# Rebalancing engine work and pulling batch-norm and layer-norm steps earlier in a two-layer graph attention kernel

A Trainium2 kernel in Tile, reviewed for correctness before it was run.

## The reference

~~~python
import numpy as np
import jax
import jax.numpy as jnp
def _softmax(x, axis=-1):
    return jax.nn.softmax(x, axis=axis)
def _gelu(x):
    return jax.nn.gelu(x, approximate=True)
def _silu(x):
    return jax.nn.silu(x)
def _sigmoid(x):
    return jax.nn.sigmoid(x)
def _layernorm(x, axis=-1, eps=1e-5):
    m = jnp.mean(x, axis=axis, keepdims=True)
    v = jnp.var(x, axis=axis, keepdims=True)
    return (x - m) / jnp.sqrt(v + eps)
def _scatter_add(tgt, idx, src, axis=0):
    return tgt.at[idx].add(src)
def _segment_sum(src, seg, n):
    return jax.ops.segment_sum(src, seg, n)
kernel_name = 'mk_adj_preln_d2_adj_512_a88942'
def setup_inputs(seed: int = 0):
    np.random.seed(seed)
    _w = jnp.asarray
    def _rec_inputs():
        import jax
        import jax.numpy as jnp
        _gk = jax.random.key(seed)
        x = -0.001003 + 1 * jax.random.normal(jax.random.fold_in(_gk, 1), (4096, 512), jnp.float32)
        _w = (1.0 + jnp.arange(4096, dtype=jnp.float32)) ** -0.5
        _w = _w / _w.mean()
        _pij = jnp.clip(0.0078125 * _w[:, None] * _w[None, :], 0.0, 1.0)
        _a = jax.random.uniform(jax.random.fold_in(_gk, 2), (4096, 4096)) < _pij
        _a = jnp.logical_or(_a, jnp.eye(4096, dtype=bool))
        _af = _a.astype(jnp.float32)
        adj = _af
        return x, adj
    x, adj = _rec_inputs()
    def _L0_gnn_setup():
        import jax, jax.numpy as jnp
        import numpy as np
        N, F, H = (3072, 512, 4)
        D = F // H
        ALPHA = 0.5
        EPS = 1e-06
        def _batchnorm(x, gamma, beta):
            m = jnp.mean(x, axis=0)
            v = jnp.var(x, axis=0)
            return (x - m) * jax.lax.rsqrt(v + EPS) * gamma + beta
        def _masked_softmax(scores, mask):
            s = jnp.where(mask, scores, -jnp.inf)
            att = jax.nn.softmax(s, axis=-1)
            return jnp.where(mask, att, 0.0)
        def _mlp_block(x, Wm, bm, g, b):
            h = jax.nn.elu(x @ Wm.T + bm) + x
            return _batchnorm(h, g, b)
        key = jax.random.key(seed)
        ks = jax.random.split(key, 12)
        X = jax.random.normal(ks[0], (N, F), dtype=jnp.float32)
        eye = jnp.eye(N, dtype=jnp.float32)
        local = (jax.random.uniform(ks[1], (N, N)) < 32.0 / N).astype(jnp.float32)
        local = jnp.clip(local + eye, 0.0, 1.0)
        longr = (jax.random.uniform(ks[2], (N, N)) < 16.0 / N).astype(jnp.float32)
        longr = jnp.clip(longr + eye, 0.0, 1.0)
        W = jax.random.normal(ks[3], (H, D, D), dtype=jnp.float32) * 0.1
        V = jax.random.normal(ks[4], (H, 2, D, 1), dtype=jnp.float32) * 0.1
        return {'X': X, 'local_pattern': local, 'long_range_pattern': longr, 'W': W, 'V': V, 'enc_bn_gamma': jnp.ones((F,), jnp.float32), 'enc_bn_beta': jnp.zeros((F,), jnp.float32), 'enc_mlp_W': jax.random.normal(ks[5], (F, F), dtype=jnp.float32) * 0.02, 'enc_mlp_b': jnp.zeros((F,), jnp.float32), 'enc_mlp_bn_gamma': jnp.ones((F,), jnp.float32), 'enc_mlp_bn_beta': jnp.zeros((F,), jnp.float32), 'dec_mlp_W': jax.random.normal(ks[6], (F, F), dtype=jnp.float32) * 0.02, 'dec_mlp_b': jnp.zeros((F,), jnp.float32), 'dec_mlp_bn_gamma': jnp.ones((F,), jnp.float32), 'dec_mlp_bn_beta': jnp.zeros((F,), jnp.float32)}
    _L0_gnn_all = _L0_gnn_setup()
    _L0_gnn_in = {k: v for k, v in _L0_gnn_all.items() if k in ('W', 'V', 'enc_bn_gamma', 'enc_bn_beta', 'enc_mlp_W', 'enc_mlp_b', 'enc_mlp_bn_gamma', 'enc_mlp_bn_beta', 'dec_mlp_W', 'dec_mlp_b', 'dec_mlp_bn_gamma', 'dec_mlp_bn_beta', )}
    del _L0_gnn_all
    def _L1_gnn_setup():
        import jax, jax.numpy as jnp
        import numpy as np
        N, F, H, FO = (4096, 512, 4, 128)
        NEG_INF = -10000000000.0
        LRELU_ALPHA = 0.2
        key = jax.random.key(seed)
        k_x, k_a, k_w, k_as, k_an = jax.random.split(key, 5)
        X = jax.random.normal(k_x, (N, F), dtype=jnp.float32)
        A = (jax.random.uniform(k_a, (N, N)) < 0.01).astype(jnp.float32)
        A = jnp.minimum(A + jnp.eye(N, dtype=jnp.float32), 1.0)
        W = jax.random.normal(k_w, (H, F, FO), dtype=jnp.float32) * 0.05
        b = jnp.zeros((H, FO), dtype=jnp.float32)
        a_self = jax.random.normal(k_as, (H, FO), dtype=jnp.float32) * 0.05
        a_neigh = jax.random.normal(k_an, (H, FO), dtype=jnp.float32) * 0.05
        return {'X': X, 'A': A, 'W': W, 'b': b, 'a_self': a_self, 'a_neigh': a_neigh}
    _L1_gnn_all = _L1_gnn_setup()
    _L1_gnn_in = {k: v for k, v in _L1_gnn_all.items() if k in ('W', 'b', 'a_self', 'a_neigh', )}
    del _L1_gnn_all
    return {
        "x": x,
        "adj": adj,
        "L0_gnn_W": _L0_gnn_in["W"],
        "L0_gnn_V": _L0_gnn_in["V"],
        "L0_gnn_enc_bn_gamma": _L0_gnn_in["enc_bn_gamma"],
        "L0_gnn_enc_bn_beta": _L0_gnn_in["enc_bn_beta"],
        "L0_gnn_enc_mlp_W": _L0_gnn_in["enc_mlp_W"],
        "L0_gnn_enc_mlp_b": _L0_gnn_in["enc_mlp_b"],
        "L0_gnn_enc_mlp_bn_gamma": _L0_gnn_in["enc_mlp_bn_gamma"],
        "L0_gnn_enc_mlp_bn_beta": _L0_gnn_in["enc_mlp_bn_beta"],
        "L0_gnn_dec_mlp_W": _L0_gnn_in["dec_mlp_W"],
        "L0_gnn_dec_mlp_b": _L0_gnn_in["dec_mlp_b"],
        "L0_gnn_dec_mlp_bn_gamma": _L0_gnn_in["dec_mlp_bn_gamma"],
        "L0_gnn_dec_mlp_bn_beta": _L0_gnn_in["dec_mlp_bn_beta"],
        "L1_gnn_W": _L1_gnn_in["W"],
        "L1_gnn_b": _L1_gnn_in["b"],
        "L1_gnn_a_self": _L1_gnn_in["a_self"],
        "L1_gnn_a_neigh": _L1_gnn_in["a_neigh"],
    }
def reference(x, adj, L0_gnn_W, L0_gnn_V, L0_gnn_enc_bn_gamma, L0_gnn_enc_bn_beta, L0_gnn_enc_mlp_W, L0_gnn_enc_mlp_b, L0_gnn_enc_mlp_bn_gamma, L0_gnn_enc_mlp_bn_beta, L0_gnn_dec_mlp_W, L0_gnn_dec_mlp_b, L0_gnn_dec_mlp_bn_gamma, L0_gnn_dec_mlp_bn_beta, L1_gnn_W, L1_gnn_b, L1_gnn_a_self, L1_gnn_a_neigh):
    import jax
    import jax.numpy as jnp
    def _L0_gnn_ref(X, local_pattern, long_range_pattern, W, V, enc_bn_gamma, enc_bn_beta, enc_mlp_W, enc_mlp_b, enc_mlp_bn_gamma, enc_mlp_bn_beta, dec_mlp_W, dec_mlp_b, dec_mlp_bn_gamma, dec_mlp_bn_beta):
        import jax, jax.numpy as jnp
        import numpy as np
        N, F, H = (3072, 512, 4)
        D = F // H
        ALPHA = 0.5
        EPS = 1e-06
        def _batchnorm(x, gamma, beta):
            m = jnp.mean(x, axis=0)
            v = jnp.var(x, axis=0)
            return (x - m) * jax.lax.rsqrt(v + EPS) * gamma + beta
        def _masked_softmax(scores, mask):
            s = jnp.where(mask, scores, -jnp.inf)
            att = jax.nn.softmax(s, axis=-1)
            return jnp.where(mask, att, 0.0)
        def _mlp_block(x, Wm, bm, g, b):
            h = jax.nn.elu(x @ Wm.T + bm) + x
            return _batchnorm(h, g, b)
        n = X.shape[0]
        Xh = X.reshape(n, H, D).transpose(1, 0, 2)
        Xw = jnp.einsum('hnd,hde->hne', Xh, W)
        f1 = jnp.einsum('hnd,hd->hn', Xw, V[:, 0, :, 0])
        f2 = jnp.einsum('hnd,hd->hn', Xw, V[:, 1, :, 0])
        sig = jax.nn.sigmoid(f1[:, :, None] + f2[:, None, :])
        lmask = (local_pattern != 0)[None]
        gmask = (long_range_pattern != 0)[None]
        local_att = _masked_softmax(local_pattern[None] * sig, lmask)
        long_att = _masked_softmax(long_range_pattern[None] * sig, gmask)
        att = ALPHA * long_att + (1.0 - ALPHA) * local_att
        Xa = jnp.einsum('hij,hjd->hid', att, Xw)
        Xc = Xa.transpose(1, 0, 2).reshape(n, F)
        Xn = _batchnorm(Xc, enc_bn_gamma, enc_bn_beta)
        emb = _mlp_block(Xn, enc_mlp_W, enc_mlp_b, enc_mlp_bn_gamma, enc_mlp_bn_beta)
        Yh = emb.reshape(n, H, D).transpose(1, 0, 2)
        Y = jnp.einsum('hij,hjd->hid', att, Yh)
        Y = jnp.einsum('hnd,hed->hne', Y, W)
        Yc = Y.transpose(1, 0, 2).reshape(n, F)
        Yc = jax.nn.elu(Yc)
        out = _mlp_block(Yc, dec_mlp_W, dec_mlp_b, dec_mlp_bn_gamma, dec_mlp_bn_beta)
        return out
    def _L1_gnn_ref(X, A, W, b, a_self, a_neigh):
        import jax, jax.numpy as jnp
        import numpy as np
        N, F, H, FO = (4096, 512, 4, 128)
        NEG_INF = -10000000000.0
        LRELU_ALPHA = 0.2
        feats = jnp.einsum('nf,hfo->hno', X, W)
        e_s = jnp.einsum('hno,ho->hn', feats, a_self)
        e_n = jnp.einsum('hno,ho->hn', feats, a_neigh)
        logits = e_s[:, :, None] + e_n[:, None, :]
        logits = jnp.where(logits > 0, logits, LRELU_ALPHA * logits)
        logits = logits + NEG_INF * (1.0 - A)[None, :, :]
        attn = jax.nn.softmax(logits, axis=-1)
        out = jnp.einsum('hnm,hmo->hno', attn, feats)
        out = out + b[:, None, :]
        out = jnp.transpose(out, (1, 0, 2)).reshape(X.shape[0], -1)
        return jax.nn.relu(out)
    h = jnp.maximum(_layernorm(x, axis=-1), 0.0)
    x = x + _L0_gnn_ref(h, adj, adj, L0_gnn_W, L0_gnn_V, L0_gnn_enc_bn_gamma, L0_gnn_enc_bn_beta, L0_gnn_enc_mlp_W, L0_gnn_enc_mlp_b, L0_gnn_enc_mlp_bn_gamma, L0_gnn_enc_mlp_bn_beta, L0_gnn_dec_mlp_W, L0_gnn_dec_mlp_b, L0_gnn_dec_mlp_bn_gamma, L0_gnn_dec_mlp_bn_beta)
    h = jnp.maximum(_layernorm(x, axis=-1), 0.0)
    x = x + _L1_gnn_ref(h, adj, L1_gnn_W, L1_gnn_b, L1_gnn_a_self, L1_gnn_a_neigh)
    return x
~~~

## The kernel before

This version passed the check below.

~~~python
from contextlib import ExitStack
import concourse.bass as bass
import concourse.tile as tile
from concourse import mybir
from concourse.masks import make_identity
from concourse._compat import with_exitstack
FP = mybir.dt.float32
U8 = mybir.dt.uint8
AF = mybir.ActivationFunctionType
ALU = mybir.AluOpType
AX = mybir.AxisListType
PSUM = bass.MemoryType.PSUM
DRAM = bass.MemoryType.DRAM
N, F, H, D, P = 4096, 512, 4, 128, 128
IB = 512
NIB = N // IB
NJ = N // P
C = IB // P
TB = 2048
NTB = N // TB
SB = TB // IB
MG = 8
DX = D + 2
BN_EPS = 1e-6
LN_EPS = 1e-5
TINY = 1e-30
G_MAX = 75.0
ENC_FIRST = (), (5, 6, 8, 9, 19, 20, 21, 22)
ENC = (1, 4, 6, 9, 12, 14, 17, 20, 22, 24), (10, 11, 13, 15)
GAT = (1, 3, 5, 7, 9, 11, 13, 15, 17, 19, 21, 24), (10, 12)
ONES = 4
EP = 2
VECS = [
    "enc_bn_gamma", "enc_bn_beta", "enc_mlp_b", "enc_mlp_bn_gamma", "enc_mlp_bn_beta",
    "dec_mlp_b", "dec_mlp_bn_gamma", "dec_mlp_bn_beta", "b",
]
@with_exitstack
def kernel_body(ctx, tc, x, xT, adjT, w0, w0T, v0, wencT, wdecT, vecs, w1, w1T, a1, outT):
    nc = tc.nc
    consts = ctx.enter_context(tc.tile_pool(name="consts", bufs=1))
    dram = ctx.enter_context(tc.tile_pool(name="dram", bufs=1, space=DRAM))
    psum = ctx.enter_context(tc.tile_pool(name="psum", bufs=7, space=PSUM))
    psum1 = ctx.enter_context(tc.tile_pool(name="psum1", bufs=1, space=PSUM))
    big = ctx.enter_context(tc.tile_pool(name="big", bufs=1))
    R = [big.tile([P, N], FP, name=f"R{i}") for i in range(5)]
    w = big.tile([P, C, F], FP, name="w")
    def nodes(r, ib):
        return r[:, ib * IB:(ib + 1) * IB]
    def block(r, j):
        return r[:, j * D:(j + 1) * D]
    def bank():
        return psum.tile([P, IB], FP, name="ps")
    def bank1():
        return psum1.tile([P, IB], FP, name="den")
    ident = consts.tile([P, P], FP, name="ident")
    make_identity(nc, ident)
    ones = consts.tile([P, P], FP, name="ones")
    nc.gpsimd.memset(ones, 1.0)
    w0Ts = consts.tile([P, H, D], FP, name="w0Ts")
    nc.scalar.dma_start(w0Ts, w0T)
    vec = consts.tile([P, len(VECS), 4], FP, name="vec")
    nc.scalar.dma_start(vec, vecs)
    def vec_of(name):
        return vec[:, VECS.index(name), :]
    score = consts.tile([P, NIB, 2, H, C], FP, name="score")
    jcol = consts.tile([P, NIB, H, C], FP, name="jcol")
    jcol2 = consts.tile([P, NIB, H, C], FP, name="jcol2")
    nq = consts.tile([P, NIB, H, C], FP, name="nq")
    def column(t, j, h):
        return t[:, j // C, h, j % C:j % C + 1]
    def scores_of(ib, c, k):
        return score[:, ib, :, 2 * k:2 * k + 2, c].rearrange("p s h -> p h s")
    wa = consts.tile([P, C, H, 2], FP, name="wa")
    ssum = consts.tile([P, H], FP, name="ssum")
    mbc = consts.tile([P, H], FP, name="mbc")
    st_att = consts.tile([P, C, NIB, 6], FP, name="st_att")
    st_mlp = consts.tile([P, C, NIB, 6], FP, name="st_mlp")
    coefs = consts.tile([P, 4, C], FP, name="coefs")
    bias = consts.tile([P, C], FP, name="bias")
    rows = [dram.tile([H, IB], FP, name=f"rows{i}") for i in range(NIB)]
    rows1 = [dram.tile([H, IB], FP, name=f"rows1_{i}") for i in range(NIB)]
    dens = [[dram.tile([SB, IB], FP, name=f"dens{h}_{t}") for t in range(NTB)] for h in range(H)]
    rinvs = [[dram.tile([1, TB], FP, name=f"rinvs{h}_{t}") for t in range(NTB)] for h in range(H)]
    ekeep = [[[dram.tile([P, TB], FP, name=f"ekeep{h}_{t}_{k}") for k in range(NJ // 4)] for t in range(NTB)]
             for h in range(H)]
    dacc = [[dram.tile([P, TB], FP, name=f"dacc{n}_{k}") for k in range(2)] for n in range(2)]
    masks = [[dram.tile([MG * P, TB], U8, name=f"mask{t}_{g}") for g in range(NJ // MG)] for t in range(NTB)]
    def everywhere(d, row, lo, n):
        return bass.AP(tensor=d.tensor, offset=d.offset + row * d.shape[-1] + lo, ap=[[0, P], [1, n]])
    def rsqrt(dst, var, eps):
        nc.vector.tensor_scalar_add(dst, var, eps)
        nc.scalar.activation(dst, dst, AF.Sqrt)
        nc.vector.reciprocal(dst, dst)
    def bn_coefs(st, gamma, beta, a, b, lo, hi):
        mv = consts.tile([P, C, 2], FP, name="bmv", bufs=2)
        for fb in range(lo, hi):
            nc.vector.bn_aggr(mv[:, fb, :], st[:, fb].rearrange("p c s -> p (c s)"))
        a, b, mv = a[:, lo:hi], b[:, lo:hi], mv[:, lo:hi]
        rsqrt(a, mv[:, :, 1], BN_EPS)
        nc.vector.tensor_mul(a, a, vec_of(gamma)[:, lo:hi])
        nc.vector.tensor_mul(b, mv[:, :, 0], a)
        nc.vector.tensor_sub(b, vec_of(beta)[:, lo:hi], b)
    def heads_of(pv):
        return pv[:, 0:2 * DX].rearrange("p (h x) -> p h x", x=DX)
    def store_rows(work, dst, ib):
        pr = bank1()
        nc.tensor.transpose(pr[0:H * C, 0:P], score[:, ib, 0].rearrange("p h c -> p (h c)"), ident)
        fr = work.tile([H * C, P], FP, name="fr")
        nc.vector.tensor_copy(fr, pr[0:H * C, 0:P])
        return nc.sync.dma_start(dst.rearrange("h (c p) -> (h c) p", p=P), fr)
    def load_row(rowb, rowsd, h, tb):
        for s in range(SB):
            nc.sync.dma_start(rowb[:, s * IB:(s + 1) * IB], everywhere(rowsd[tb * SB + s], h, 0, IB))
        return rowb
    def attention(what, keep, pools, weights, values, rowsd, out, finish, ebufs, modes=None, invert=None,
                  kept=None, rowprep=None, sums=None, halfway=None, row0=None):
        spool, made = pools, 0
        if invert is not None:
            acc = spool.tile([P, TB], FP, name="acc") if sums is None else sums
        def weight_tile():
            nonlocal made
            made += 1
            if made % (EP + ebufs) < EP:
                return keep.tile([P, TB], FP, name="e", tag="ek", bufs=EP)
            return spool.tile([P, TB], FP, name="e", bufs=ebufs)
        def denominators(h, tb, den):
            dsb = spool.tile([P, IB], FP, name="dsb")
            nc.scalar.copy(dsb, den)
            nc.gpsimd.dma_start(dens[h][tb], dsb[0:P:32, :])
            dcol = spool.tile([P, TB // P], FP, name="dcol", bufs=2)
            nc.gpsimd.dma_start(dcol, dens[h][tb].rearrange("s (q k) -> (s q) k", k=TB // P))
            return dcol
        def invert_them(h, tb, dcol):
            nc.vector.tensor_scalar(dcol, dcol, invert[0], None, invert[1])
            nc.vector.reciprocal(dcol, dcol)
            nc.gpsimd.dma_start(rinvs[h][tb].rearrange("o (p k) -> (o p) k", k=TB // P), dcol)
        def spread(h, tb, s):
            rb = spool.tile([P, IB], FP, name="rb", bufs=2)
            nc.gpsimd.dma_start(rb, everywhere(rinvs[h][tb], 0, s * IB, IB))
            return rb
        def at(j, f):
            later.setdefault(j, []).append(f)
        def ending(h, tb, outs):
            rbs = {}
            for s, o in enumerate(outs):
                at(4 + 3 * s, lambda s=s: rbs.update({s: spread(h, tb, s)}))
                for k, f in enumerate(finish):
                    at(6 + 3 * s + 2 * k, lambda f=f, s=s, o=o: f(spool, h, tb, s, o, rbs[s], False))
        later = {}
        for h in range(H):
            for tb in range(NTB):
                last = (h, tb) == (H - 1, NTB - 1)
                moved, by_ones = modes(h * NTB + tb) if modes is not None else ((), ())
                if row0 is not None and h + tb == 0:
                    rowb = row0
                else:
                    rowb = load_row(keep.tile([P, TB], FP, name="rowb", bufs=2), rowsd, h, tb)
                if rowprep is not None:
                    rowprep(rowb, h)
                if invert is not None:
                    den = bank1()
                    begun = False
                def add_to_den(t, stop=False):
                    nonlocal begun
                    for s in range(SB):
                        nc.tensor.matmul(den[s * 32:(s + 1) * 32, :], ones[:, 0:32], t[:, s * IB:(s + 1) * IB],
                                         start=not begun, stop=stop)
                    begun = True
                po = [bank() for _ in range(SB)]
                first, held, back, stores = True, [], [], []
                dram_sums = dacc[tb]
                for j in range(NJ):
                    for f in later.pop(j, []):
                        f()
                    if last and halfway is not None and j == NJ // 2:
                        halfway()
                    if moved and j == NJ - 2:
                        for d in dram_sums:
                            back.append(weight_tile())
                            nc.gpsimd.dma_start(back[-1], d)
                    e = weight_tile()
                    store = j % 4 == 3 and kept is not None
                    if store and kept == "read":
                        nc.sync.dma_start(e, ekeep[h][tb][j // 4])
                    else:
                        a = keep.tile([P, TB], U8, name="a", bufs=5)
                        nc.sync.dma_start(a, masks[tb][j // MG][(j % MG) * P:(j % MG + 1) * P, :])
                        weights(e, rowb, a, j, h)
                        for k, t in stores:
                            nc.scalar.dma_start(ekeep[h][tb][k], t)
                        stores = [(j // 4, e)] if store else []
                    for s in range(SB):
                        nc.tensor.matmul(po[s], block(values[h], j), e[:, s * IB:(s + 1) * IB],
                                         start=(j == 0), stop=(j == NJ - 1))
                    if invert is None:
                        continue
                    if j in moved:
                        k = moved.index(j)
                        if k < 2:
                            nc.gpsimd.dma_start(dram_sums[k], e)
                        else:
                            nc.gpsimd.dma_start(dram_sums[k % 2], e, accum_op=ALU.add)
                    elif j in by_ones:
                        held.append(e)
                        if len(held) == ONES or j == by_ones[-1]:
                            for t in held:
                                add_to_den(t)
                            held = []
                    elif first:
                        nc.vector.tensor_copy(acc, e)
                        first = False
                    else:
                        nc.vector.tensor_add(acc, acc, e)
                for k, t in stores:
                    nc.scalar.dma_start(ekeep[h][tb][k], t)
                if invert is not None:
                    for t in back:
                        add_to_den(t)
                    add_to_den(acc, True)
                outs = [out(spool, h, tb, s, po[s]) for s in range(SB)]
                if last and invert is not None:
                    inv = spool.tile([P, IB], FP, name="dsb")
                    nc.vector.tensor_scalar(inv, den, invert[0], None, invert[1])
                    nc.vector.reciprocal(inv, inv)
                    if kept is not None:
                        nc.gpsimd.dma_start(rinvs[h][tb].rearrange("o (s i) -> (o s) i", i=IB), inv[0:P:32, :])
                    for s, o in enumerate(outs):
                        rb = bank()
                        nc.tensor.matmul(rb, ident[:, 32 * s:32 * s + 1].to_broadcast([P, P]), inv,
                                         start=True, stop=True)
                        for f in finish:
                            f(spool, h, tb, s, o, rb, True)
                    continue
                if last:
                    for s, o in enumerate(outs):
                        rb = spread(h, tb, s)
                        for f in finish:
                            f(spool, h, tb, s, o, rb, True)
                    continue
                if invert is not None:
                    dcol = denominators(h, tb, den)
                    at(3, lambda h=h, tb=tb, d=dcol: invert_them(h, tb, d))
                ending(h, tb, outs)
    def tanh_weights(e, rowb, a, j, h):
        nc.scalar.activation(e, rowb, AF.Tanh, bias=column(score[:, :, 1], j, h), scale=0.5)
        nc.scalar.activation(e, e, AF.Exp, scale=0.5)
        nc.vector.tensor_mul(e, e, a)
    def multiply(o, rb, last):
        (nc.vector if last else nc.gpsimd).tensor_mul(o, o, rb)
    a_att, b_att, a_mlp, b_mlp = (coefs[:, k, :] for k in range(4))
    with tc.tile_pool(name="keep", bufs=1) as keep:
        with tc.tile_pool(name="f_small", bufs=1) as small, tc.tile_pool(name="f_work", bufs=2) as work:
            xs, loads = [], []
            w0x = small.tile([P, H, DX], FP, name="w0x")
            v0s = small.tile([P, H, 2], FP, name="v0s")
            nc.scalar.dma_start(v0s, v0)
            nc.scalar.dma_start(w0x[:, :, 0:D], w0)
            for ib in range(NIB):
                xs.append(work.tile([P, C, F], FP, name="xs", bufs=5))
                loads.append(nc.sync.dma_start(xs[ib], x[ib * IB:(ib + 1) * IB, :].rearrange("(c p) f -> p c f", p=P)))
            for t in range(NTB):
                for g in range(NJ // MG):
                    cast = nc.gpsimd.dma_start(masks[t][g], adjT[g * MG * P:(g + 1) * MG * P, t * TB:(t + 1) * TB])
                    tc.add_manual_dep(cast.ins, loads[NIB - 3].ins.name,
                                      mybir.DependencyInfo(mybir.DependencyClass.Sync, mybir.DependencyReason.DATA),
                                      reason="features first")
            for ib in range(NIB):
                st = work.tile([P, C, 6], FP, name="st")
                mv = work.tile([P, C, 2], FP, name="mv")
                for c in range(C):
                    nc.vector.bn_stats(st[:, c, :], xs[ib][:, c, :])
                for c in range(C):
                    nc.vector.bn_aggr(mv[:, c, :], st[:, c, :])
                rstd = work.tile([P, C], FP, name="rstd")
                rsqrt(rstd, mv[:, :, 1], LN_EPS)
                if ib == 0:
                    pw = bank1()
                    for h in range(H):
                        nc.tensor.matmul(pw[:, 2 * h:2 * h + 2], w0Ts[:, h, :], v0s[:, h, :], start=True, stop=True)
                    pwh = pw[:, 0:2 * H].rearrange("p (h s) -> p h s", s=2)
                    nc.vector.tensor_copy(w0x[:, :, D], pwh[:, :, 0])
                    nc.vector.tensor_scalar_mul(w0x[:, :, D + 1], pwh[:, :, 1], 0.5)
                hT = work.tile([P, C, IB], FP, name="hT")
                for c in range(C):
                    hn = work.tile([P, F], FP, name="hn")
                    nc.vector.tensor_scalar(hn, xs[ib][:, c, :], mv[:, c, 0:1], rstd[:, c:c + 1],
                                            ALU.subtract, ALU.mult)
                    pt = bank().rearrange("p (f n) -> p f n", n=P)
                    for fb in range(C):
                        nc.tensor.transpose(pt[:, fb, :], hn[:, fb * P:(fb + 1) * P], ident)
                    nc.scalar.activation(hT[:, :, c * P:(c + 1) * P], pt, AF.Relu)
                for c in range(C):
                    j = ib * C + c
                    for k in range(2):
                        pv = heads_of(bank())
                        for h in range(2):
                            nc.tensor.matmul(pv[:, h, :], hT[:, 2 * k + h, c * P:(c + 1) * P], w0x[:, 2 * k + h, :],
                                             start=True, stop=True)
                            last_act = nc.scalar.copy(block(R[2 * k + h], j), pv[:, h, 0:D])
                        nc.vector.tensor_copy(scores_of(ib, c, k), pv[:, :, D:DX])
                last_rows = store_rows(work, rows[ib], ib)
                if ib == SB - 1:
                    row0 = load_row(keep.tile([P, TB], FP, name="rowb", bufs=2), rows, 0, 0)
        xc = [R[4], R[0], R[1], R[2]]
        def out_enc(spool, h, tb, s, po):
            o = nodes(xc[h], tb * SB + s)
            nc.vector.tensor_copy(o, po)
            return o
        def scaled(spool, h, tb, s, o, rb, last):
            multiply(o, rb, last)
        def statistics(spool, h, tb, s, o, rb, last):
            nc.vector.bn_stats(st_att[:, h, tb * SB + s, :], o)
        nc.sync.dma_start(w, wencT.rearrange("(c p) o -> p c o", p=P))
        with tc.tile_pool(name="enc", bufs=1) as spool:
            with tc.issue_after(last_act.ins), tc.issue_after(last_rows.ins):
                attention("enc", keep, spool, tanh_weights, R[0:4], rows, out_enc, (scaled, statistics), 7,
                          lambda n: ENC if n else ENC_FIRST, (TINY, ALU.max), "write", row0=row0,
                          halfway=lambda: bn_coefs(st_att, "enc_bn_gamma", "enc_bn_beta", a_att, b_att, 0, C - 1))
        def mlp_block(work, w, src, dst, gamma, beta, scale, between, early=None):
            def product(z, o, ib, lo, hi):
                for fb in range(lo, hi):
                    nc.tensor.matmul(z, w[:, fb, o * P:(o + 1) * P], nodes(src[fb], ib),
                                     start=(fb == 0), stop=(fb == C - 1))
            for o in range(C):
                zs = {}
                if o == 0:
                    for ib in range(NIB - 1):
                        zs[ib] = bank()
                        product(zs[ib], o, ib, 0, C - 1)
                    if early is not None:
                        early()
                for ib in range(NIB):
                    if ib in zs:
                        z = zs[ib]
                        product(z, o, ib, C - 1, C)
                    else:
                        z = bank()
                        product(z, o, ib, 0, C)
                    ex = work.tile([P, IB], FP, name="ex")
                    re = work.tile([P, IB], FP, name="re")
                    nc.scalar.activation(ex, z, AF.Exp, bias=bias[:, o:o + 1])
                    nc.scalar.activation(re, z, AF.Relu, bias=bias[:, o:o + 1])
                    nc.vector.scalar_tensor_tensor(ex, ex, 1.0, re, ALU.min, ALU.add)
                    d = nodes(dst[o], ib)
                    if scale is None:
                        nc.vector.tensor_add(d, nodes(src[o], ib), ex)
                    else:
                        nc.vector.scalar_tensor_tensor(d, nodes(src[o], ib), scale[:, o:o + 1], ex, ALU.mult, ALU.add)
                    nc.vector.bn_stats(st_mlp[:, o, ib, :], d)
                    between(o, ib)
                bn_coefs(st_mlp, gamma, beta, a_mlp, b_mlp, o, o + 1)
        with tc.tile_pool(name="m_small", bufs=1) as small, tc.tile_pool(name="m_work", bufs=3) as work:
            yc = [R[3]] + [small.tile([P, N], FP, name=f"yc{o}") for o in range(1, C)]
            def scale_weights(fb):
                nc.vector.tensor_scalar_mul(w[:, fb, :], w[:, fb, :], a_att[:, fb:fb + 1])
            def add_to_bias(lo, hi, base):
                pb = bank1()
                for o in range(C):
                    for fb in range(lo, hi):
                        nc.tensor.matmul(pb[:, o:o + 1], w[:, fb, o * P:(o + 1) * P], b_att[:, fb:fb + 1],
                                         start=(fb == lo), stop=(fb == hi - 1))
                nc.vector.tensor_add(bias, pb[:, 0:C], base)
            add_to_bias(0, C - 1, vec_of("enc_mlp_b"))
            for fb in range(C - 1):
                scale_weights(fb)
            def last_head():
                bn_coefs(st_att, "enc_bn_gamma", "enc_bn_beta", a_att, b_att, C - 1, C)
                add_to_bias(C - 1, C, bias)
                scale_weights(C - 1)
            mlp_block(work, w, xc, yc, "enc_mlp_bn_gamma", "enc_mlp_bn_beta", a_att, lambda o, ib: None, last_head)
            for h in range(H):
                w2 = work.tile([P, D], FP, name="w2", bufs=2)
                nc.vector.tensor_scalar_mul(w2, w0Ts[:, h, :], a_mlp[:, h:h + 1])
                bb = work.tile([P, P], FP, name="bb", bufs=1)
                nc.vector.tensor_scalar_mul(bb, ones, b_mlp[:, h:h + 1])
                pc = bank1()
                nc.tensor.matmul(pc[:, 0:D], bb, w0Ts[:, h, :], start=True, stop=True)
                cr = work.tile([P, 1, D], FP, name="cr", bufs=2)
                nc.vector.tensor_copy(cr[:, 0, :], pc[:, 0:D])
                for ib in range(NIB):
                    pv = bank().rearrange("p (c d) -> p c d", d=D)
                    for c in range(C):
                        nc.tensor.matmul(pv[:, c, :], block(yc[h], ib * C + c), w2, start=True, stop=True)
                    nc.vector.tensor_add(nodes(xc[h], ib).rearrange("p (c d) -> p c d", d=D), pv,
                                         cr.to_broadcast([P, C, D]))
        xd = [R[3], R[4], R[0], R[1]]
        def out_dec(spool, h, tb, s, po):
            o = nodes(xd[h], tb * SB + s)
            nc.scalar.copy(o, po)
            return o
        def elu(spool, h, tb, s, o, rb, last):
            ex = spool.tile([P, IB], FP, name="exd", bufs=2)
            nc.scalar.activation(ex, o, AF.Exp)
            nc.vector.tensor_scalar_min(ex, ex, 1.0)
            nc.vector.scalar_tensor_tensor(o, o, 0.0, ex, ALU.max, ALU.add)
        nc.sync.dma_start(w, wdecT.rearrange("(c p) o -> p c o", p=P))
        with tc.tile_pool(name="dec", bufs=1) as spool:
            attention("dec", keep, spool, tanh_weights, xc, rows, out_dec, (scaled, elu), 4, kept="read")
    v1 = xd
    with tc.tile_pool(name="l_small", bufs=1) as small, tc.tile_pool(name="l_work", bufs=2) as work:
        x1 = [R[2]] + [small.tile([P, N], FP, name=f"x1_{o}") for o in range(1, C)]
        pb = bank1()
        for o in range(C):
            for fb in range(C):
                nc.tensor.matmul(pb[:, o:o + 1], w[:, fb, o * P:(o + 1) * P], ones[:, 0:1],
                                 start=(fb == 0), stop=(fb == C - 1))
        nc.vector.tensor_sub(bias, vec_of("dec_mlp_b"), pb[:, 0:C])
        S = [small.tile([P, IB], FP, name=f"S{i}") for i in range(NIB)]
        w1Ts = work.tile([P, H, F], FP, name="hT")
        nc.scalar.dma_start(w1Ts, w1T)
        a1s = small.tile([P, H, 2], FP, name="a1s")
        nc.scalar.dma_start(a1s, a1)
        def residual(o, ib):
            d = nodes(x1[o], ib)
            xt = work.tile([P, IB], FP, name="xt")
            nc.sync.dma_start(xt, xT[o * P:(o + 1) * P, ib * IB:(ib + 1) * IB])
            nc.scalar.activation(d, d, AF.Identity, bias=b_mlp[:, o:o + 1], scale=a_mlp[:, o:o + 1])
            nc.vector.tensor_add(d, d, xt)
            if o == 1:
                nc.gpsimd.tensor_add(S[ib], nodes(x1[0], ib), d)
            elif o > 1:
                (nc.gpsimd if o < C - 1 else nc.vector).tensor_add(S[ib], S[ib], d)
            if o == C - 1:
                nc.sync.dma_start(nodes(outT[o * P:(o + 1) * P, :], ib), d)
            elif ib == NIB - 1:
                nc.sync.dma_start(outT[o * P:(o + 1) * P, :], x1[o])
        def between(o, ib):
            if o in (1, 2):
                residual(o - 1, ib)
            elif o == C - 1 and ib >= NIB // 2:
                residual(o - 1, ib - NIB // 2)
        mlp_block(work, w, xd, x1, "dec_mlp_bn_gamma", "dec_mlp_bn_beta", None,
                  between)
        w1x = small.tile([P, C, H, DX], FP, name="w1x")
        for fb in range(C):
            nc.scalar.dma_start(w1x[:, fb, :, 0:D], w1[fb * P:(fb + 1) * P, :].rearrange("p (h d) -> p h d", d=D))
        pw = bank1()
        for fb in range(C):
            for h in range(H):
                k = 2 * (fb * H + h)
                nc.tensor.matmul(pw[:, k:k + 2], w1Ts[:, h, fb * P:(fb + 1) * P], a1s[:, h, :], start=True, stop=True)
        nc.vector.tensor_copy(w1x[:, :, :, D:DX], pw[:, 0:2 * C * H].rearrange("p (c h s) -> p c h s", h=H, s=2))
        mean_of = small.tile([P, P], FP, name="mean_of")
        nc.gpsimd.memset(mean_of, 1.0 / F)
        vacc = small.tile([P, H, D], FP, name="vacc")
        for ib in range(NIB):
            if ib >= NIB // 2:
                residual(C - 2, ib)
            residual(C - 1, ib)
            pm = bank()
            nc.tensor.matmul(pm, mean_of, S[ib], start=True, stop=True)
            hT = work.tile([P, C, IB], FP, name="hT")
            for fb in range(C):
                nc.vector.tensor_sub(hT[:, fb, :], nodes(x1[fb], ib), pm)
            sq = work.tile([P, C, IB], FP, name="sq", bufs=1)
            for fb in range(C):
                nc.scalar.activation(sq[:, fb, :], hT[:, fb, :], AF.Square)
                nc.scalar.activation(hT[:, fb, :], hT[:, fb, :], AF.Relu)
            nc.vector.tensor_reduce(S[ib], sq.rearrange("p c n -> p n c"), AX.X, ALU.add)
            pq = bank1()
            for c in range(C):
                nc.tensor.matmul(pq[:, c:c + 1], S[ib][:, c * P:(c + 1) * P], mean_of[:, 0:1], start=True, stop=True)
            rstd = work.tile([P, C], FP, name="rstd1")
            rsqrt(rstd, pq[:, 0:C], LN_EPS)
            for c in range(C):
                j = ib * C + c
                r = rstd[:, c:c + 1]
                for k in range(2):
                    b = bank()
                    for fb in range(C):
                        nc.tensor.matmul(b[:, 0:2 * DX], hT[:, fb, c * P:(c + 1) * P],
                                         w1x[:, fb, 2 * k:2 * k + 2, :].rearrange("p h x -> p (h x)"),
                                         start=(fb == 0), stop=(fb == C - 1))
                    pv = heads_of(b)
                    for h in range(2):
                        nc.scalar.activation(block(v1[2 * k + h], j), pv[:, h, 0:D], AF.Identity, scale=r)
                    nc.vector.tensor_scalar_mul(scores_of(ib, c, k), pv[:, :, D:DX], r)
                for h in range(H):
                    if j == 1:
                        nc.gpsimd.tensor_add(vacc[:, h, :], block(v1[h], 0), block(v1[h], 1))
                    elif j > 1:
                        nc.gpsimd.tensor_add(vacc[:, h, :], vacc[:, h, :], block(v1[h], j))
            store_rows(work, rows1[ib], ib)
            if ib == SB - 1:
                row0 = load_row(w.rearrange("p c f -> p (c f)"), rows1, 0, 0)
        mloc = small.tile([P, H], FP, name="mloc")
        nc.vector.tensor_reduce(mloc, score[:, :, 1].rearrange("p i h c -> p h i c"), AX.XY, ALU.max)
        pt = bank1()
        nc.tensor.transpose(pt[0:H, 0:P], mloc, ident)
        mrow = small.tile([H, 1], FP, name="mrow")
        nc.vector.tensor_reduce(mrow, pt[0:H, 0:P], AX.X, ALU.max)
        mdiag = small.tile([H, H], FP, name="mdiag")
        nc.vector.tensor_scalar_mul(mdiag, ident[0:H, 0:H], mrow)
        pm = bank1()
        nc.tensor.matmul(pm[:, 0:H], ones[0:H, :], mdiag, start=True, stop=True)
        nc.vector.tensor_copy(mbc, pm[:, 0:H])
        nc.vector.tensor_sub(jcol, score[:, :, 1], mbc.unsqueeze(1).unsqueeze(3).to_broadcast([P, NIB, H, C]))
        nc.scalar.activation(jcol2, jcol, AF.Exp, scale=0.2)
        nc.scalar.activation(jcol, jcol, AF.Exp)
        nc.vector.tensor_scalar_mul(nq, jcol2, -1.0)
        pss = bank1()
        for h in range(H):
            nc.tensor.matmul(pss[:, h:h + 1], vacc[:, h, :], ones[:, 0:1], start=True, stop=True)
        nc.vector.tensor_scalar_mul(ssum, pss[:, 0:H], TINY)
    def rowprep_gat(rowb, h):
        nc.vector.tensor_scalar(rowb, rowb, mbc[:, h:h + 1], G_MAX, ALU.add, ALU.min)
        nc.scalar.activation(rowb, rowb, AF.Exp, scale=0.8)
    def gat_weights(e, rowb, a, j, h):
        nc.scalar.activation(e, rowb, AF.Relu, bias=column(nq, j, h), scale=column(jcol, j, h))
        nc.vector.scalar_tensor_tensor(e, e, column(jcol2, j, h), a, ALU.add, ALU.mult)
    def out_gat(spool, h, tb, s, po):
        o = R[2][:, TB + s * IB:TB + (s + 1) * IB]
        nc.scalar.activation(o, po, AF.Identity, bias=ssum[:, h:h + 1])
        return o
    def scaled_gat(spool, h, tb, s, o, rb, last):
        multiply(o, rb, last)
    def add_to_output(spool, h, tb, s, o, rb, last):
        nc.scalar.activation(o, o, AF.Relu, bias=vec_of("b")[:, h:h + 1])
        nc.gpsimd.dma_start(nodes(outT[h * P:(h + 1) * P, :], tb * SB + s), o, accum_op=ALU.add)
    with tc.tile_pool(name="gat", bufs=1) as spool:
        attention("gat", spool, spool, gat_weights, v1, rows1, out_gat, (scaled_gat, add_to_output), 7, lambda n: GAT,
                  (N * TINY, ALU.add), rowprep=rowprep_gat, sums=R[2][:, 0:TB], row0=row0)
def _inputs(x, adj, w):
    import numpy as np
    vecs = np.stack([w[k].reshape(4, 128) for k in ("L0_gnn_" + n for n in VECS[:-1])] + [w["L1_gnn_b"]])
    w1 = w["L1_gnn_W"]
    return {
        "x": x,
        "xT": x.T,
        "adjT": adj.T,
        "w0": w["L0_gnn_W"].transpose(1, 0, 2),
        "w0T": w["L0_gnn_W"].transpose(2, 0, 1),
        "v0": w["L0_gnn_V"][..., 0].transpose(2, 0, 1),
        "wencT": w["L0_gnn_enc_mlp_W"].T,
        "wdecT": w["L0_gnn_dec_mlp_W"].T,
        "vecs": vecs.transpose(2, 0, 1),
        "w1": w1.transpose(1, 0, 2).reshape(w1.shape[1], -1),
        "w1T": w1.transpose(2, 0, 1),
        "a1": np.stack([w["L1_gnn_a_self"], w["L1_gnn_a_neigh"]]).transpose(2, 1, 0),
    }
def kernel(**inputs):
    import numpy as np
    import concourse.bacc as bacc
    from concourse.bass_utils import run_bass_kernel_spmd
    inputs = {k: np.asarray(v) for k, v in inputs.items()}
    x, adj = inputs.pop("x"), inputs.pop("adj")
    nc = bacc.Bacc("TRN2", target_bir_lowering=False, num_devices=1)
    arrays, args = {}, []
    for name, a in _inputs(x, adj, inputs).items():
        a = np.ascontiguousarray(a)
        arrays[f"in_{name}"] = a
        args.append(nc.dram_tensor(f"in_{name}", a.shape, mybir.dt.from_np(a.dtype), kind="ExternalInput").ap())
    args.append(nc.dram_tensor("out_0", (F, N), FP, kind="ExternalOutput").ap())
    with tile.TileContext(nc) as tc:
        kernel_body(tc, *args)
    r = run_bass_kernel_spmd(nc, [arrays], core_ids=[0])
    return np.ascontiguousarray(r.results[0]["out_0"].T)
~~~

## The change

The change shifts load between engines and shortens the stretches where the tensor engine waits. More attention weight tiles are summed by accumulating DMA, the normalised features are made on GpSimd, and all output scaling goes to VectorE. The encoder's bias and weight folding for the first three heads moves into the middle of the last attention pass. The second layer norm is software-pipelined one node block ahead, and kept weight tiles are stored three steps after they are made.

~~~diff
--- before.py
+++ after.py
@@ -25,10 +25,10 @@
 LN_EPS = 1e-5
 TINY = 1e-30
 G_MAX = 75.0
 ENC_FIRST = (), (5, 6, 8, 9, 19, 20, 21, 22)
-ENC = (1, 4, 6, 9, 12, 14, 17, 20, 22, 24), (10, 11, 13, 15)
-GAT = (1, 3, 5, 7, 9, 11, 13, 15, 17, 19, 21, 24), (10, 12)
+ENC = (1, 3, 6, 8, 11, 13, 16, 18, 20, 22, 24), (10, 12, 14, 15)
+GAT = (1, 3, 5, 7, 9, 11, 13, 15, 17, 19, 21, 23, 25), (10, 12)
 ONES = 4
 EP = 2
 VECS = [
     "enc_bn_gamma", "enc_bn_beta", "enc_mlp_b", "enc_mlp_bn_gamma", "enc_mlp_bn_beta",
@@ -89,9 +89,9 @@
         return bass.AP(tensor=d.tensor, offset=d.offset + row * d.shape[-1] + lo, ap=[[0, P], [1, n]])
     def rsqrt(dst, var, eps):
         nc.vector.tensor_scalar_add(dst, var, eps)
         nc.scalar.activation(dst, dst, AF.Sqrt)
-        nc.vector.reciprocal(dst, dst)
+        return nc.vector.reciprocal(dst, dst)
     def bn_coefs(st, gamma, beta, a, b, lo, hi):
         mv = consts.tile([P, C, 2], FP, name="bmv", bufs=2)
         for fb in range(lo, hi):
             nc.vector.bn_aggr(mv[:, fb, :], st[:, fb].rearrange("p c s -> p (c s)"))
@@ -185,11 +185,13 @@
                     else:
                         a = keep.tile([P, TB], U8, name="a", bufs=5)
                         nc.sync.dma_start(a, masks[tb][j // MG][(j % MG) * P:(j % MG + 1) * P, :])
                         weights(e, rowb, a, j, h)
-                        for k, t in stores:
+                        if store:
+                            stores.append((j // 4, e))
+                        if j % 4 == 2 and stores:
+                            k, t = stores.pop()
                             nc.scalar.dma_start(ekeep[h][tb][k], t)
-                        stores = [(j // 4, e)] if store else []
                     for s in range(SB):
                         nc.tensor.matmul(po[s], block(values[h], j), e[:, s * IB:(s + 1) * IB],
                                          start=(j == 0), stop=(j == NJ - 1))
                     if invert is None:
@@ -244,10 +246,8 @@
     def tanh_weights(e, rowb, a, j, h):
         nc.scalar.activation(e, rowb, AF.Tanh, bias=column(score[:, :, 1], j, h), scale=0.5)
         nc.scalar.activation(e, e, AF.Exp, scale=0.5)
         nc.vector.tensor_mul(e, e, a)
-    def multiply(o, rb, last):
-        (nc.vector if last else nc.gpsimd).tensor_mul(o, o, rb)
     a_att, b_att, a_mlp, b_mlp = (coefs[:, k, :] for k in range(4))
     with tc.tile_pool(name="keep", bufs=1) as keep:
         with tc.tile_pool(name="f_small", bufs=1) as small, tc.tile_pool(name="f_work", bufs=2) as work:
             xs, loads = [], []
@@ -271,25 +271,28 @@
                     nc.vector.bn_stats(st[:, c, :], xs[ib][:, c, :])
                 for c in range(C):
                     nc.vector.bn_aggr(mv[:, c, :], st[:, c, :])
                 rstd = work.tile([P, C], FP, name="rstd")
-                rsqrt(rstd, mv[:, :, 1], LN_EPS)
-                if ib == 0:
-                    pw = bank1()
-                    for h in range(H):
-                        nc.tensor.matmul(pw[:, 2 * h:2 * h + 2], w0Ts[:, h, :], v0s[:, h, :], start=True, stop=True)
-                    pwh = pw[:, 0:2 * H].rearrange("p (h s) -> p h s", s=2)
-                    nc.vector.tensor_copy(w0x[:, :, D], pwh[:, :, 0])
-                    nc.vector.tensor_scalar_mul(w0x[:, :, D + 1], pwh[:, :, 1], 0.5)
+                last_dve = rsqrt(rstd, mv[:, :, 1], LN_EPS)
                 hT = work.tile([P, C, IB], FP, name="hT")
                 for c in range(C):
                     hn = work.tile([P, F], FP, name="hn")
-                    nc.vector.tensor_scalar(hn, xs[ib][:, c, :], mv[:, c, 0:1], rstd[:, c:c + 1],
+                    nc.gpsimd.tensor_scalar(hn, xs[ib][:, c, :], mv[:, c, 0:1], rstd[:, c:c + 1],
                                             ALU.subtract, ALU.mult)
                     pt = bank().rearrange("p (f n) -> p f n", n=P)
                     for fb in range(C):
-                        nc.tensor.transpose(pt[:, fb, :], hn[:, fb * P:(fb + 1) * P], ident)
+                        last_pe = nc.tensor.transpose(pt[:, fb, :], hn[:, fb * P:(fb + 1) * P], ident)
                     nc.scalar.activation(hT[:, :, c * P:(c + 1) * P], pt, AF.Relu)
+                if ib == 0:
+                    pw = bank1()
+                    with tc.issue_after(last_pe.ins):
+                        for h in range(H):
+                            nc.tensor.matmul(pw[:, 2 * h:2 * h + 2], w0Ts[:, h, :], v0s[:, h, :],
+                                             start=True, stop=True)
+                    pwh = pw[:, 0:2 * H].rearrange("p (h s) -> p h s", s=2)
+                    with tc.issue_after(last_dve.ins):
+                        nc.vector.tensor_copy(w0x[:, :, D], pwh[:, :, 0])
+                        nc.vector.tensor_scalar_mul(w0x[:, :, D + 1], pwh[:, :, 1], 0.5)
                 for c in range(C):
                     j = ib * C + c
                     for k in range(2):
                         pv = heads_of(bank())
@@ -306,17 +309,31 @@
             o = nodes(xc[h], tb * SB + s)
             nc.vector.tensor_copy(o, po)
             return o
         def scaled(spool, h, tb, s, o, rb, last):
-            multiply(o, rb, last)
+            nc.vector.tensor_mul(o, o, rb)
         def statistics(spool, h, tb, s, o, rb, last):
             nc.vector.bn_stats(st_att[:, h, tb * SB + s, :], o)
         nc.sync.dma_start(w, wencT.rearrange("(c p) o -> p c o", p=P))
+        def scale_weights(fb):
+            nc.vector.tensor_scalar_mul(w[:, fb, :], w[:, fb, :], a_att[:, fb:fb + 1])
+        def add_to_bias(lo, hi, base):
+            pb = bank()
+            for o in range(C):
+                for fb in range(lo, hi):
+                    nc.tensor.matmul(pb[:, o:o + 1], w[:, fb, o * P:(o + 1) * P], b_att[:, fb:fb + 1],
+                                     start=(fb == lo), stop=(fb == hi - 1))
+            nc.vector.tensor_add(bias, pb[:, 0:C], base)
+        def three_heads():
+            bn_coefs(st_att, "enc_bn_gamma", "enc_bn_beta", a_att, b_att, 0, C - 1)
+            add_to_bias(0, C - 1, vec_of("enc_mlp_b"))
+            for fb in range(C - 1):
+                scale_weights(fb)
         with tc.tile_pool(name="enc", bufs=1) as spool:
             with tc.issue_after(last_act.ins), tc.issue_after(last_rows.ins):
                 attention("enc", keep, spool, tanh_weights, R[0:4], rows, out_enc, (scaled, statistics), 7,
                           lambda n: ENC if n else ENC_FIRST, (TINY, ALU.max), "write", row0=row0,
-                          halfway=lambda: bn_coefs(st_att, "enc_bn_gamma", "enc_bn_beta", a_att, b_att, 0, C - 1))
+                          halfway=three_heads)
         def mlp_block(work, w, src, dst, gamma, beta, scale, between, early=None):
             def product(z, o, ib, lo, hi):
                 for fb in range(lo, hi):
                     nc.tensor.matmul(z, w[:, fb, o * P:(o + 1) * P], nodes(src[fb], ib),
@@ -350,20 +367,8 @@
                     between(o, ib)
                 bn_coefs(st_mlp, gamma, beta, a_mlp, b_mlp, o, o + 1)
         with tc.tile_pool(name="m_small", bufs=1) as small, tc.tile_pool(name="m_work", bufs=3) as work:
             yc = [R[3]] + [small.tile([P, N], FP, name=f"yc{o}") for o in range(1, C)]
-            def scale_weights(fb):
-                nc.vector.tensor_scalar_mul(w[:, fb, :], w[:, fb, :], a_att[:, fb:fb + 1])
-            def add_to_bias(lo, hi, base):
-                pb = bank1()
-                for o in range(C):
-                    for fb in range(lo, hi):
-                        nc.tensor.matmul(pb[:, o:o + 1], w[:, fb, o * P:(o + 1) * P], b_att[:, fb:fb + 1],
-                                         start=(fb == lo), stop=(fb == hi - 1))
-                nc.vector.tensor_add(bias, pb[:, 0:C], base)
-            add_to_bias(0, C - 1, vec_of("enc_mlp_b"))
-            for fb in range(C - 1):
-                scale_weights(fb)
             def last_head():
                 bn_coefs(st_att, "enc_bn_gamma", "enc_bn_beta", a_att, b_att, C - 1, C)
                 add_to_bias(C - 1, C, bias)
                 scale_weights(C - 1)
@@ -442,9 +447,9 @@
         nc.vector.tensor_copy(w1x[:, :, :, D:DX], pw[:, 0:2 * C * H].rearrange("p (c h s) -> p c h s", h=H, s=2))
         mean_of = small.tile([P, P], FP, name="mean_of")
         nc.gpsimd.memset(mean_of, 1.0 / F)
         vacc = small.tile([P, H, D], FP, name="vacc")
-        for ib in range(NIB):
+        def centred(ib):
             if ib >= NIB // 2:
                 residual(C - 2, ib)
             residual(C - 1, ib)
             pm = bank()
@@ -456,14 +461,24 @@
             for fb in range(C):
                 nc.scalar.activation(sq[:, fb, :], hT[:, fb, :], AF.Square)
                 nc.scalar.activation(hT[:, fb, :], hT[:, fb, :], AF.Relu)
             nc.vector.tensor_reduce(S[ib], sq.rearrange("p c n -> p n c"), AX.X, ALU.add)
+            return hT
+        def deviation(ib):
             pq = bank1()
             for c in range(C):
                 nc.tensor.matmul(pq[:, c:c + 1], S[ib][:, c * P:(c + 1) * P], mean_of[:, 0:1], start=True, stop=True)
             rstd = work.tile([P, C], FP, name="rstd1")
             rsqrt(rstd, pq[:, 0:C], LN_EPS)
+            return rstd
+        hT = centred(0)
+        rstd = deviation(0)
+        for ib in range(NIB):
             for c in range(C):
+                if c == 1 and ib < NIB - 1:
+                    hT_next = centred(ib + 1)
+                if c == C - 1 and ib < NIB - 1:
+                    rstd_next = deviation(ib + 1)
                 j = ib * C + c
                 r = rstd[:, c:c + 1]
                 for k in range(2):
                     b = bank()
@@ -482,8 +497,9 @@
                         nc.gpsimd.tensor_add(vacc[:, h, :], vacc[:, h, :], block(v1[h], j))
             store_rows(work, rows1[ib], ib)
             if ib == SB - 1:
                 row0 = load_row(w.rearrange("p c f -> p (c f)"), rows1, 0, 0)
+            hT, rstd = hT_next, rstd_next
         mloc = small.tile([P, H], FP, name="mloc")
         nc.vector.tensor_reduce(mloc, score[:, :, 1].rearrange("p i h c -> p h i c"), AX.XY, ALU.max)
         pt = bank1()
         nc.tensor.transpose(pt[0:H, 0:P], mloc, ident)
@@ -508,13 +524,14 @@
     def gat_weights(e, rowb, a, j, h):
         nc.scalar.activation(e, rowb, AF.Relu, bias=column(nq, j, h), scale=column(jcol, j, h))
         nc.vector.scalar_tensor_tensor(e, e, column(jcol2, j, h), a, ALU.add, ALU.mult)
     def out_gat(spool, h, tb, s, po):
-        o = R[2][:, TB + s * IB:TB + (s + 1) * IB]
+        o = (w.rearrange("p c f -> p (c f)")[:, s * IB:(s + 1) * IB] if tb % 2
+             else R[2][:, TB + s * IB:TB + (s + 1) * IB])
         nc.scalar.activation(o, po, AF.Identity, bias=ssum[:, h:h + 1])
         return o
     def scaled_gat(spool, h, tb, s, o, rb, last):
-        multiply(o, rb, last)
+        nc.vector.tensor_mul(o, o, rb)
     def add_to_output(spool, h, tb, s, o, rb, last):
         nc.scalar.activation(o, o, AF.Relu, bias=vec_of("b")[:, h:h + 1])
         nc.gpsimd.dma_start(nodes(outT[h * P:(h + 1) * P, :], tb * SB + s), o, accum_op=ALU.add)
     with tc.tile_pool(name="gat", bufs=1) as spool:
~~~

## The check

The check is the build for the chip, then a run in the instruction-level simulator with its race detector on. The run must end, and the outputs must be finite and agree with the reference within bounds. The ways it can end:

A. it passes
B. a data race: two accesses to the same memory (SBUF, PSUM or DRAM) that nothing orders, a PSUM bank conflict among them
C. a semaphore race: a wait that different increments can meet, or an increment or clear that is not ordered with a wait and can change what the wait sees
D. deadlock or hang: instructions wait on each other for ever, whether the build finds the cycle, the simulator stops, or the run times out
E. NaN or inf turns up in an output or on the way
F. wrong values: finite, but they differ from the reference by more than the check allows
G. a read of memory that was never written or still holds another tile's data, or an access out of bounds
H. the build refuses the kernel: no space, an operand or instruction that the hardware rules do not allow, or a check of the builder such as low-precision accumulation
I. the chip stops the program with an error

## The review, before the run

**Least trusted place: `add_to_bias`, now taking `pb = bank()` instead of `pb = bank1()`.** It has two callers.

First caller, `three_heads`, at `j == NJ // 2` of the last encoder pass. `den` holds the only slot of `psum1`, so `bank1()` would not be free there. Pool `psum` has `bufs=7`: four slots hold `po`, and the previous pass's four are freed by `out_enc`. A fifth tile fits. This caller is safe.

Second caller, `last_head`, passed as `early` to the encoder `mlp_block`. That function begins with `for ib in range(NIB - 1): zs[ib] = bank()`.
- `NIB` is 8, so seven tiles of tag `ps` are written by `product(zs[ib], o, ib, 0, C - 1)`.
- The pool has exactly seven slots. The Trainium skill's page on PSUM gives eight 2 KiB banks per partition, and `psum1` has the eighth.
- Only then does `early()` run, and `pb` is the eighth live tile.

A slot can return only when some `zs[ib]` has had its last access.
- `zs[0]` still needs `product(z, o, ib, C - 1, C)`, which reads `w[:, 3, :]` after `scale_weights(C - 1)` has written it.
- `scale_weights(C - 1)` must wait for the `add_to_bias(C - 1, C, bias)` matmuls, which read the unscaled `w[:, 3, :]`.
- Those matmuls write `pb`, which has no slot.
- The Exp and Relu that drain `zs[0]` also read `bias`, which `add_to_bias` produces from `pb`.

Both paths close a cycle. Reordering does not help, because tiles of one tag get their slots in code order and `pb` comes after all seven `zs`. The old code avoided this with `bank1()`, free once the attention ends. The slot allocator should report the cycle at build.

**Checked and found safe**
- Kept stores: tiles from j = 3, 7, ..., 27 are popped at j = 6, 10, ..., 30, and j = 31 is flushed after the loop. There are nine weight slots, and e3 keeps its slot at least until its store at j = 6 has finished.
- `ENC` and `GAT`: moved and ones indices are disjoint. The last moved steps are 24 and 25, before the read-back at 30. The first two moved tiles overwrite `dram_sums` and the rest accumulate. The held span is 10 to 15, inside nine slots.
- `hn` on GpSimd: every operand is in SBUF, so the rule that GpSimd cannot reach PSUM is kept.
- Mask casts wait for `loads[5]`, which needs the slot of `xs[0]` (`bufs=5`), now freed by a GpSimd instruction. The casts are not ready until then, so the scheduler places block 0's `hn` first and there is no cycle.
- `issue_after(last_pe.ins)` and `issue_after(last_dve.ins)`: both targets precede the block and neither needs `pw`. `w0x` is complete before its first matmul by tracked dependencies.
- `three_heads` statistics: heads 0 to 2 are finished during (3, 0), and `bn_coefs` reads only those.
- Pipelined layer norm: two `hT` slots hold the current and the next block. `rstd1` has two slots and `sq` is local to `centred`. `bank1` use in `deviation` and `store_rows` is sequential. At the last block `hT_next` is stale but defined and not used.
- `out_gat` using `w` for odd `tb`: 4 × 512 = 2048 columns fit. `row0` in `w` is last read in pass (0, 0), before the first write at the end of (0, 1).
- Numerics: the same fp32 operations move to another engine, and the order of the sums changes slightly.

Chances: A 3%, B 1%, C 1%, D 90%, E 0.5%, F 1%, G 0.5%, H 2.5%, I 0.5%.

Forecast: D

## The result

The version deadlocked.

~~~text
DeadlockException: Deadlock detected!
Tile rowb_5788 (needed by I-5789, InstDMACopy from kernel.py::113) is waiting for a slot of tag 'rowb' (without tag= or offset=, a tile's tag is its name) of pool 'keep' (bufs=2); all of that tag's slots are held by rowb_5158, rowb_5459.
Tile e_5223 (needed by I-5226, InstActivation from kernel.py::247) is waiting for a slot of tag 'ek' of pool 'keep' (bufs=2); all of that tag's slots are held by e_5167, e_5213.
Tile a_5250 (needed by I-5251, InstDMACopy from kernel.py::187) is waiting for a slot of tag 'a' (without tag= or offset=, a tile's tag is its name) of pool 'keep' (bufs=5); all of that tag's slots are held by a_5178, a_5188, a_5204, a_5224, a_5240.
Tile ps_4533 (needed by I-4534, InstMatmult from kernel.py::323) is waiting for a slot of tag 'ps' (without tag= or offset=, a tile's tag is its name) of pool 'psum' (bufs=7); all of that tag's slots are held by ps_4497, ps_4501, ps_4505, ps_4509, ps_4513, ps_4517, ps_4521.
If the tiles on a line above must be live at the same time, raise bufs= for their tag or give some of them another tag.
  line 571, in kernel: with tile.TileContext(nc) as tc:
~~~

## The repair

A later version passed the same check. Against the failing version:

~~~diff
--- before.py
+++ after.py
@@ -316,8 +316,7 @@
         nc.sync.dma_start(w, wencT.rearrange("(c p) o -> p c o", p=P))
         def scale_weights(fb):
             nc.vector.tensor_scalar_mul(w[:, fb, :], w[:, fb, :], a_att[:, fb:fb + 1])
-        def add_to_bias(lo, hi, base):
-            pb = bank()
+        def add_to_bias(pb, lo, hi, base):
             for o in range(C):
                 for fb in range(lo, hi):
                     nc.tensor.matmul(pb[:, o:o + 1], w[:, fb, o * P:(o + 1) * P], b_att[:, fb:fb + 1],
@@ -325,7 +324,7 @@
             nc.vector.tensor_add(bias, pb[:, 0:C], base)
         def three_heads():
             bn_coefs(st_att, "enc_bn_gamma", "enc_bn_beta", a_att, b_att, 0, C - 1)
-            add_to_bias(0, C - 1, vec_of("enc_mlp_b"))
+            add_to_bias(bank(), 0, C - 1, vec_of("enc_mlp_b"))
             for fb in range(C - 1):
                 scale_weights(fb)
         with tc.tile_pool(name="enc", bufs=1) as spool:
@@ -370,7 +369,7 @@
             yc = [R[3]] + [small.tile([P, N], FP, name=f"yc{o}") for o in range(1, C)]
             def last_head():
                 bn_coefs(st_att, "enc_bn_gamma", "enc_bn_beta", a_att, b_att, C - 1, C)
-                add_to_bias(C - 1, C, bias)
+                add_to_bias(bank1(), C - 1, C, bias)
                 scale_weights(C - 1)
             mlp_block(work, w, xc, yc, "enc_mlp_bn_gamma", "enc_mlp_bn_beta", a_att, lambda o, ib: None, last_head)
             for h in range(H):
~~~

## Why

**The fault.** `add_to_bias` now begins with `pb = bank()`, where the version before had `pb = bank1()`. One of its two callers, `last_head`, runs when pool `psum` has nothing left to give.

`last_head` is passed to the encoder's `mlp_block` as `early`. At `o == 0` the code order is:

1. `for ib in range(NIB - 1): zs[ib] = bank()`, each followed by `product(zs[ib], o, ib, 0, C - 1)`. With `NIB` at 8, that is seven tiles of tag `ps`, and the pool has `bufs=7`.
2. `early()`, that is `bn_coefs`, then `add_to_bias(C - 1, C, bias)` with an eighth `ps` tile, then `scale_weights(C - 1)`.
3. The second loop: `product(z, o, ib, C - 1, C)`, then the Exp and Relu that drain `z`.

The holders are step 1 and the waiter is step 2. A holder gives up its slot only after step 3, which waits on step 2 twice. The Exp and Relu read `bias`, which `add_to_bias` writes from `pb`. The last product reads `w[:, 3, :]` after `scale_weights(C - 1)`, which must follow the matmuls that read it into `pb`. So `pb` waits for a `zs` slot, and every `zs` waits for `pb`.

**The message.** `ps_4533` is needed by a matmul at line 323, the matmul in `add_to_bias`. The numbers fit one counter shared by tiles and instructions, an inference that the list supports:

- The holders `ps_4497` to `ps_4521` are seven tiles, four apart: one tile and three matmuls each. The last group ends at 4524.
- `bn_coefs` for one head takes one tile and seven instructions, 4525 to 4532.
- Then come `ps_4533` and I-4534.

**The other three lines are consequences.** All come later in code order, in the decoder attention, whose `rowb`, `ek` and `a` tiles live in the already open pool `keep`.

- `ek`: counting from `e_5167` (j = 0), with ten numbers per computed step and six per read step, `e_5213` is j = 5 and `e_5223` is j = 6. The two holders are read by matmuls that also read `xc`, written after the encoder MLP.
- `a`: `a_5250` is j = 9 by the same count. Among its holders, `a_5224` is the mask of the waiting `e_5223`. `a_5178`, `a_5188`, `a_5204` and `a_5240` belong to j = 1, 2, 4 and 8, whose `e` tiles come from pool `dec`. That `dec` has no space before the MLP pools end fits this, but no line says so.
- `rowb`: the holders start the first two decoder passes and the waiter the third.

**The repair.** `add_to_bias` takes `pb` from its caller. The deciding line is `add_to_bias(bank1(), C - 1, C, bias)`. It puts the tile in `psum1`, whose slot returns when the last encoder pass has read `den`. Nothing else in steps 1 to 3 takes that slot, so the cycle is gone; this is a cure.

`add_to_bias(bank(), 0, C - 1, vec_of("enc_mlp_b"))` keeps the failing version's choice for `three_heads`, and it passes. There four `po` tiles and one more fit in seven. The new parameter only carries the choice.

Raising `bufs` was not open: the Trainium skill's page on PSUM gives eight banks per partition, and `psum` and `psum1` take them all.

Everything else in the change is untouched by the repair and stands in the passing version: the new `ENC` and `GAT`, the later stores, GpSimd's `hn`, the pipelined layer norm and `w` as an output buffer. None had a part in the deadlock.

**Not settled.** No run shown tells whether `bank1()` would also have worked at the halfway point, where `den` is live.

## On a chip

No program comes out of this version: the exception is raised while the kernel is built, at `with tile.TileContext(nc) as tc:`, so nothing reaches a chip. The cycle is nonetheless real in the code, because the eighth `ps` tile cannot be placed before one of the seven is drained, and none can be drained without it. This rests on the tool message and the code.

## The review in hindsight

The review named the fault, its place and the letter. The deciding step was to trace both callers of `add_to_bias` separately instead of stopping at the one for which the line was changed. `three_heads` fits with four `po` tiles; `last_head` comes after "seven tiles of tag `ps`", which it counted against `bufs=7`.

It then asked what each `zs` tile still needed before release and found both paths back to `pb`, through `bias` and through `w[:, 3, :]`. It also closed the escape by reordering: tiles of one tag take their slots in code order. The tool's `ps` line shows exactly this, seven holders and a waiter at the matmul of `add_to_bias`.

The places it cleared, among them the kept stores, the mask casts and the pipelined layer norm, stand unchanged in the version that passed. It did not foresee the `rowb`, `ek` and `a` lines, but these follow from the same cycle.

## What to carry to other kernels

When a helper that allocates a tile changes its pool, or is moved so that a second place can call it, count the live tiles of that tag at every call, not only at the one that prompted the change. Where a loop takes all slots of a tag on purpose, any further tile of that tag before the first release must not feed the work that releases them. In a deadlock report with several lines, look at the waiter that is earliest in code order first; here the later waiters only stood behind it.
